# A change to a kernel

A Trainium2 kernel in raw Bass. Each change is traced through the code before it is run; then its result is given, and at the end why.

## The inputs

From the reference program:

~~~python
kernel_name = 'mk_xattn_seq_d2_seqx_r8_a694d0'
~~~

The reference program's inputs, by name, type and shape:

~~~text
x: float32 [16, 256, 128]
ctx_1024: float32 [16, 1601, 128]
mask_BxSxS_ik0: int32 [16, 256, 256]
mask_BxSxS2_if1: int32 [16, 256, 1601]
L0_xattn_sa_wq: float32 [128, 128]
L0_xattn_sa_bq: float32 [128]
L0_xattn_sa_wk: float32 [128, 128]
L0_xattn_sa_bk: float32 [128]
L0_xattn_sa_wv: float32 [128, 128]
L0_xattn_sa_bv: float32 [128]
L0_xattn_sa_wo: float32 [128, 128]
L0_xattn_sa_bo: float32 [128]
L0_xattn_ca_wq: float32 [128, 128]
L0_xattn_ca_bq: float32 [128]
L0_xattn_ca_wk: float32 [128, 128]
L0_xattn_ca_bk: float32 [128]
L0_xattn_ca_wv: float32 [128, 128]
L0_xattn_ca_bv: float32 [128]
L0_xattn_ca_wo: float32 [128, 128]
L0_xattn_ca_bo: float32 [128]
L0_xattn_ln1_g: float32 [128]
L0_xattn_ln1_b: float32 [128]
L0_xattn_ln2_g: float32 [128]
L0_xattn_ln2_b: float32 [128]
L0_xattn_ln3_g: float32 [128]
L0_xattn_ln3_b: float32 [128]
L0_xattn_router_w: float32 [128, 8]
L0_xattn_router_b: float32 [8]
L0_xattn_e_w1: float32 [8, 128, 512]
L0_xattn_e_b1: float32 [8, 512]
L0_xattn_e_w2: float32 [8, 512, 128]
L0_xattn_e_b2: float32 [8, 128]
L1_xattn_norm1_w: float32 [128]
L1_xattn_norm2_w: float32 [128]
L1_xattn_norm3_w: float32 [128]
L1_xattn_sa_wq: float32 [128, 128]
L1_xattn_sa_wk: float32 [128, 128]
L1_xattn_sa_wv: float32 [128, 128]
L1_xattn_sa_wo: float32 [128, 128]
L1_xattn_ca_wq: float32 [128, 128]
L1_xattn_ca_wk: float32 [128, 128]
L1_xattn_ca_wv: float32 [128, 128]
L1_xattn_ca_wo: float32 [128, 128]
L1_xattn_gate_w: float32 [8, 128]
L1_xattn_exp_w1: float32 [8, 512, 128]
L1_xattn_exp_w2: float32 [8, 128, 512]
L1_xattn_sh_w1: float32 [512, 128]
L1_xattn_sh_w2: float32 [128, 512]
~~~

## The kernel

This version passes the check below. Parts that the changes do not touch are left out, as marked.

~~~python
from contextlib import ExitStack
from dataclasses import dataclass, field
import numpy as np
import concourse.bass as bass
from concourse import mybir
F32 = mybir.dt.float32
F32R = mybir.dt.float32r
BF16 = mybir.dt.bfloat16
I32 = mybir.dt.int32
U32 = mybir.dt.uint32
ALU = mybir.AluOpType
ACT = mybir.ActivationFunctionType
AX = mybir.AxisListType.X
B, S, D, SK = 16, 256, 128, 1601
H, HD = 16, 8
P = 128
QT = S // P
HG = 4
NG = H // HG
GR = HG * HD
QROWS = 3 * GR
HP = 32
ROWS = 3 * HD
MROW = ROWS
VW = HD + 1
VCOLS = H * VW
VPAD = HP - VW
E0, E1, FF, TOPK = 8, 8, 512, 2
NF = FF // P
EPS = 1e-5
BIG = 2.0 ** 100
SCALE = float(1.0 / np.sqrt(np.float32(HD)))
KT = 13
KP = 7
BANK = 512
CHUNK = 404
LEAD = 2
CHUNKS = ((0, 399, 798, 1197), (0, 404, 793, 1197))
EXPERT_SLOTS = 2
LAST = 2 * B
def spans(n, step):
    return [(a, min(step, n - a)) for a in range(0, n, step)]
def wide(ap, n):
    return ap.unsqueeze(1).to_broadcast([ap.shape[0], n, ap.shape[1]])
# ... lines 45 to 59 left out
    n: int = 0
    ring: int = 0
    slot: int = 0
    prior: object = None
    beat: list = field(default_factory=list)
    led: bool = False
COST = {"SC": 0.2, "WV": 0.42, "MC": 0.1, "MS": 0.8, "SS": 0.35, "WS": 0.85, "QP": 1.75, "KC": 1.6, "VC": 1.4,
        "EF": 0.87, "ES": 1.8, "OT": 0.9, "OPT": 0.45, "OPM": 0.3, "XT": 0.45, "EBT": 0.3, "EBM": 0.3, "RT": 0.2,
        "NC": 0.45, "NS": 0.45, "SV": 0.5}
LATER = {"XT": 1.5, "RM1": 1.5, "LN1": 1.5, "RM2": 3.5, "LN2": 4.0, "OT": 2.0, "OPT": 1.5, "OPM": 1.0, "RT": 3.0,
         "R2": 3.0, "R3": 3.0, "EBT": 1.5, "EBM": 1.0, "NS": 1.5, "ML": 8.0}
D_RING = ("QP", "SV", "MS", "NS", "MC", "NC", "OT", "OPM", "KC", "VC", "RT", "EBM", "ES")
A_RING = ("XT", "SS", "WS", "SC", "OPT", "EBT", "EF")
def cost_of(item):
    if isinstance(item, list):
        return sum(cost_of(x) for x in item)
    return item.k0 if item.kind == "PAUSE" else COST.get(item.kind, 0.05)
def spaced(steps):
    return [(x, cost_of(x) + (0 if isinstance(x, list) else LATER.get(x.kind, 0))) for x in steps]
def weave(*lists):
    keyed = []
    for which, (begin, end, steps) in enumerate(lists):
        timed = spaced(steps)
        total, done = sum(cost for _, cost in timed), 0.0
        for x, cost in timed:
            keyed.append((begin + (end - begin) * (done + cost_of(x) / 2) / total, which, len(keyed), x))
            done += cost
    return [x for _, _, _, x in sorted(keyed, key=lambda k: k[:3])]
def flat(order):
    out = []
    for x in order:
        out += x if isinstance(x, list) else [x]
    return [x for x in out if x.kind != "PAUSE"]
def beat_of(steps):
    steps[0].beat = steps
    for x in steps[1:]:
        x.led = True
    return steps
def key_tiles(x):
    return [2 * x.i, 2 * x.i + 1] if not x.last else [2 * x.i]
class Plan:
    def __init__(self):
        self.at = {}
        self.waiting, self.ahead = [], []
    def make(self, kind, needs="", **more):
        step = Step(kind, **more)
        step.of = {name: self.at[name] for name in needs.split() if name in self.at}
        return step
    def put(self, name, *args, **more):
        step = self.make(*args, **more)
        self.at[name] = step
        return step
    def pause(self, us):
        return [Step("PAUSE", k0=us)]
    def loads(self, l, p, batch):
        return [self.put("x_in", "LX", "x_in_read", l=l, batch=batch), self.put("ctx", "CL", "ctx_read", batch=batch)]
    def self_masks(self, p, batch):
        out = []
        for i in range(2):
            out += self.mask(p, i, batch)
            self.at["mself"] = out[-1]
            if "ss" in self.at:
                out[-1].of["ss"] = self.at["ss"]
        return out
    def cross_masks(self, p, batch):
        out = []
        for i in range(2, 7):
            out += self.mask(p, i, batch)
            self.at["mcross", p] = out[-1]
        return out
    def mask(self, p, i, batch):
        load = self.put("words", "ML", p=p, i=i, batch=batch)
        if "mask" in self.at:
            load.of["mask"] = self.at["mask"]
        return [load, self.put("mask", "MK", "words", p=p, i=i)]
# ... lines 135 to 183 left out
    def keys(self, l, p):
        out = []
        for c, (k0, kn) in enumerate(spans(SK, 2 * BANK)):
            step = self.put("kl", "KC", "ctx", l=l, c=c, k0=k0, kn=kn, p=p)
            if c == 0:
                step.of.update({("moved", g): self.at.get(("moved", g)) for g in range(NG)})
            out.append(step)
        return out
    def values(self, l, p):
        out = []
        for i in (0, 6, 12):
            out.append(self.put(("vc", p), "VC", "ctx", l=l, i=i, last=i == 12, p=p))
        self.at["ctx_read"] = out[-1]
        return out
    def move_keys(self, g):
        return [self.put(("moved", g), "KD", "kl sc", g=g)]
# ... lines 200 to 214 left out
    def maximum_rows(self, l, p, g):
        return [self.put("nr", "NR", "mc", l=l, p=p, g=g, c=4 if l == 0 else 2),
                self.put(("nc", g), "NC", "nr", l=l, p=p, g=g)]
# ... lines 218 to 237 left out
    def attention(self, t):
        out = []
        for g in range(NG):
            for kp in range(KP):
                ahead = t * NG + g + (1 if kp < KP - LEAD else 2)
                if (kp - (KP - LEAD)) % KP == 0 and ahead < B * 2 * NG:
                    self.ahead = self.maxima(ahead // NG // B, ahead // NG % 2, ahead % NG)
                for pair in (0, 2):
                    sums, steps = self.scores(t // B, t % 2, g, kp, pair)
                    count = 2 if kp == 1 else 1
                    if ahead < B * 2 * NG:
                        steps += [self.ahead.pop(0) for _ in range(count)]
                    out.append(sums + beat_of(steps))
                if kp == KP - LEAD - 1 and ahead < B * 2 * NG:
                    rows = self.maximum_rows(ahead // NG // B, ahead // NG % 2, ahead % NG)
                    out.append(rows[0])
                elif kp == KP - LEAD and ahead - 1 < B * 2 * NG:
                    out.insert(len(out) - 1, rows[1])
            if t + 1 < LAST:
                out += self.move_keys(g)
        return out
    def first_maxima(self):
        out = self.maxima(0, 0, 0)
        out += self.maximum_rows(0, 0, 0)
        self.ahead = self.maxima(0, 0, 1)
        return out + [self.ahead.pop(0) for _ in range(2 * LEAD)]
    def last_sums(self):
        out = []
        while self.waiting:
            out += self.waiting.pop(0)
        return out
    def output(self, l, p):
        out = [self.put("otc", "OT", "wv", l=l, role="e", p=p), self.put("optc", "OPT", "otc", l=l, role="e", p=p),
               self.put("xe", "OPM", "optc", l=l, role="e", p=p)]
        out[-1].of["mid"] = self.at.get(("mid", p))
        out[-1].of["stored"] = self.at.get(("stored", p))
        return out
# ... lines 275 to 313 left out
    def hidden(self, l, p, e):
        out = []
        for half in range(2):
            step = self.put(("hidden", e), "EF", "xeT", l=l, p=p, i=e, c=half)
            step.of["load"] = self.at["load", 0, e]
            out.append(step)
        self.at["free", 0, e % EXPERT_SLOTS] = step
        return out
    def expert_out(self, l, p, e):
        step = self.make("ES", "xe comb", l=l, p=p, i=e)
        step.of["hidden"] = self.at["hidden", e]
        step.of["load"] = self.at["load", 1, e]
        self.at["xe"] = self.at["free", 1, e % EXPERT_SLOTS] = step
        return [step]
    def load_expert(self, l, e, part):
        step = self.put(("load", part, e), "EL", l=l, i=e, j=part)
        step.of["free"] = self.at.get(("free", part, e % EXPERT_SLOTS))
        return [step]
    def store(self, p, batch):
        return [self.put(("stored", p), "ST", "xe", p=p, batch=batch)]
def numbered(order):
    of_kind, rings = {}, {"d": [], "a": []}
    slots = {"d": 2, "a": 3}
    moved, loaded, groups, tanhs = {}, {}, 0, 0
    place = {id(x): i for i, x in enumerate(order)}
    for x in order:
        x.n = of_kind.get(x.kind, 0)
        of_kind[x.kind] = x.n + 1
        ring = "d" if x.kind in D_RING else "a" if x.kind in A_RING else None
        if ring:
            before, size = rings[ring], slots[ring]
            x.ring, x.slot = len(before), len(before) % size
            x.prior = before[-size] if len(before) >= size else None
            before.append(x)
        if x.kind == "KD":
            x.c = moved[x.g] = moved.get(x.g, 0) + 1
        elif x.kind == "EL":
            x.slot = x.i % EXPERT_SLOTS
            x.c = loaded.get((x.j, x.slot), 0)
            loaded[x.j, x.slot] = x.c + 1
        elif x.kind == "WV":
            x.c = groups
            groups += x.last
        elif x.kind == "EF" and x.l == 1:
            x.j, tanhs = tanhs, tanhs + 1
        x.of = {k: v for k, v in x.of.items() if v is not None and id(v) in place}
        assert all(place[id(v)] < place[id(x)] for v in x.of.values()), (x.kind, [v.kind for v in x.of.values()])
    return order
# ... lines 362 to 380 left out
        for g in range(NG):
            side += [(0.5, 0.52, plan.move_keys(g))]
        return flat(weave(*side, (0.75, 1.0, plan.first_maxima())))
    if t == LAST:
        return flat(plan.last_sums() + weave(*side))
    return flat(weave((0, 1, plan.attention(t)), *side))
NAMES = ("d_made", "d_read", "a_made", "a_read", "sums_made", "sums_read", "qx_split", "q_made", "maxima_made",
         "ln_step", "ln_var", "ln_root", "ln_scaled", "scaled", "rm_var", "rm_root", "rm_done", "rt_step", "rt_read", "rt_first",
         "rt_exp", "rt_second", "rt_gate", "rt_done", "bias_added", "silu_done", "key_high", "rows_inverted",
         "masks_made", "x_loaded", "ctx_loaded", "words_loaded")
MOVES = HG * 3
class Count:
    def __init__(self, sem):
        self.sem, self.n = sem, 0
    def mark(self, instruction):
        instruction.then_inc(self.sem, 1)
        self.n += 1
def nth(x):
    return x.n + 1
def in_ring(x):
    return x.ring + 1
def head_rows(j, n):
    return slice(HP * j, HP * j + n)
def probs_of(T, x):
    return T["probs_c"][(x.g * KP + x.i) % 2]
def wait_made(engine, M, x):
    if x.kind in D_RING:
        engine.wait_ge(M["d_read"], in_ring(x))
    elif x.kind in A_RING:
        engine.wait_ge(M["a_read"], in_ring(x))
    elif x.kind == "LX":
        engine.wait_ge(M["x_loaded"], 16 * nth(x))
    elif x.kind == "LN2":
        engine.wait_ge(M["ln_scaled"], nth(x))
    elif x.kind == "RM2":
        engine.wait_ge(M["rm_done"], nth(x))
    elif x.kind == "RS":
        engine.wait_ge(M["bias_added"], nth(x))
def wait_empty(pe, M, x):
    if x.prior:
        pe.wait_ge(M["d_read" if x.kind in D_RING else "a_read"], in_ring(x.prior))
        if x.prior.kind == "EF" and x.prior.l == 1:
            pe.wait_ge(M["silu_done"], x.prior.j + 1)
    return x.slot
def tensor_program(pe, T, M, order):
    for x in order:
        if x.led:
            continue
        if x.kind in D_RING:
            tile = T["d"][wait_empty(pe, M, x)]
        elif x.kind in A_RING:
            tile = T["a"][wait_empty(pe, M, x)]
        if x.kind == "XT":
            source = {"s": T["tmp_s"] if x.l else T["x_in"], "c": T["tmp_s"] if x.l else T["mid"][x.p],
                      "e": T["tmp_e"] if x.l else T["xe"][x.p]}[x.role]
            for made in x.of.values():
                wait_made(pe, M, made)
            for qt in range(QT):
                last = pe.transpose(tile[:, qt * P:(qt + 1) * P], source[:, qt, :], T["ident"][:])
            last.then_inc(M["a_made"], 1)
        elif x.kind == "QP":
            source = T["xT_c" if x.i == 2 else "xT_s"]
            pe.wait_ge(M["a_read"], in_ring(x.of["xc" if x.i == 2 else "xs"]))
            for g in range(NG):
                last = pe.matmul(tile[:, g * S:(g + 1) * S], T["w_pad"][:, x.l, x.i, g, :], source[:], start=True,
                                 stop=True)
            last.then_inc(M["d_made"], 1)
        elif x.kind == "SV":
            pe.wait_ge(M["a_read"], in_ring(x.of["xs"]))
            for kt in range(QT):
                last = pe.matmul(tile[:, kt * VCOLS:(kt + 1) * VCOLS], T["xT_s"][:, kt * P:(kt + 1) * P],
                                 T["w_val"][:, x.l, 0, :], start=True, stop=True)
            last.then_inc(M["d_made"], 1)
        elif x.kind in ("MS", "SS"):
            maxima = [y for y in x.beat if y.kind == "MS"]
            scores = [y for y in x.beat if y.kind == "SS"]
            for y in maxima:
                if y.g == 0 and y.j == 2:
                    pe.wait_ge(M["q_made"], nth(y.of["qs"]))
                    pe.wait_ge(M["q_made"], nth(y.of["ks"]))
                    if "mself" in y.of:
                        pe.wait_ge(M["masks_made"], nth(y.of["mself"]))
                mask = (T["mself_q"] if y.l else T["causal_q"])[:].rearrange("p a b -> p (a b)")
                for h in range(2):
                    pe.matmul(tile[:, h * BANK:(h + 1) * BANK], T["ident_b"][:], mask, start=True, stop=False)
            for y in scores:
                if y is not x:
                    wait_empty(pe, M, y)
                if y.j == 0:
                    pe.wait_ge(M["d_read"], in_ring(y.of["ns"]))
                mask = (T["mself_k"] if y.l else T["causal_k"])[:].rearrange("p a b -> p (a b)")
                pe.matmul(T["a"][y.slot][:], T["ident_b"][:], mask, start=True, stop=False)
# ... lines 473 to 487 left out
        elif x.kind in ("NS", "NC"):
# ... lines 489 to 507 left out
        elif x.kind in ("MC", "SC"):
# ... lines 509 to 523 left out
            for half in range(2):
                for y in scores:
# ... lines 526 to 531 left out
                                     start=not y.l, stop=not y.l or ends)
                    if ends:
                        last.then_inc(M["a_made"], 1)
                for y in maxima[half:half + 1]:
                    d = T["d"][wait_empty(pe, M, y) if y is not x else y.slot]
                    if "q" in y.of:
                        pe.wait_ge(M["q_made"], nth(y.of["q"]))
                    if "moved" in y.of:
                        pe.wait_ge(M["kc_moved", y.g], 16 * MOVES * y.of["moved"].c)
                    for h in range(2):
                        j, k0 = (y.j + h, y.k0) if y.l == 0 else (y.j, y.k0 + h * CHUNK)
                        rows = head_rows(j, ROWS)
                        last = pe.matmul(d[:, h * BANK:h * BANK + CHUNK],
                                         T["qc"][y.p][rows, y.g, y.i * P:(y.i + 1) * P],
                                         T["kc"][rows, y.g, k0:k0 + CHUNK], start=True, stop=True)
                    last.then_inc(M["d_made"], 1)
        elif x.kind == "WV":
            if x.j == 0:
                if "vc" in x.of:
                    pe.wait_ge(M["d_read"], in_ring(x.of["vc"]))
                if x.c >= 2:
                    pe.wait_ge(M["sums_read"], x.c - 1)
            if "sc" in x.of:
                pe.wait_ge(M["a_read"], in_ring(x.of["sc"]))
            acc = T["sums"][:, x.g % 2 * S:(x.g % 2 + 1) * S]
            half = x.j % 2 * S
# ... lines 558 to 591 left out
                last = pe.matmul(tile[:, k0:k0 + kn], T["w_key"][:, x.l, :], T["ctxT"][:, x.k0 + k0:x.k0 + k0 + kn],
                                 start=True, stop=True)
# ... lines 594 to 626 left out
        elif x.kind == "ES":
            load, hid = x.of["load"], T["hidden"][x.i % 2]
            pe.wait_ge(M["expert_loaded", 1, load.slot], 16 * (load.c + 1))
            if x.l == 0:
                pe.wait_ge(M["a_read"], in_ring(x.of["hidden"]))
            else:
                pe.wait_ge(M["silu_done"], x.of["hidden"].j + 1)
            for qt in range(QT):
                for f in range(NF):
                    last = pe.matmul(tile[:, qt * D:(qt + 1) * D], hid[:, f, qt * P:(qt + 1) * P],
                                     T["w_back"][load.slot][:, f * D:(f + 1) * D], start=f == 0, stop=f == NF - 1)
            last.then_inc(M["d_made"], 1)
def vector_program(dve, T, M, order):
    ln, rt = Count(M["ln_step"]), Count(M["rt_step"])
    for x in order:
        tile = T["d"][x.slot] if x.kind in D_RING else None
        rows = T["rows"]
        if x.kind in D_RING:
            dve.wait_ge(M["d_made"], in_ring(x))
        if x.kind == "QP":
            if x.n >= 1:
                dve.wait_ge(M["q_made"], x.n)
            dve.tensor_tensor(T["q_sum"][:], tile[:].rearrange("p (g s) -> p g s", g=NG),
                              T["b_pad"][:, x.l, x.i, :].unsqueeze(2).to_broadcast([P, NG, S]),
                              ALU.add).then_inc(M["d_read"], 1)
        elif x.kind == "SV":
            n = QT * VCOLS
            dve.tensor_tensor(T["vs"][:, 0:n].rearrange("p (k v) -> p k v", k=QT),
                              tile[:, 0:n].rearrange("p (k v) -> p k v", k=QT), wide(T["b_val"][:, x.l, 0, :], QT),
                              ALU.add).then_inc(M["d_read"], 1)
        elif x.kind == "MS":
            maxima = T["nm_s"][:].rearrange("p q (j r) -> p j q r", j=HG)
            dve.tensor_reduce(maxima[:, x.j:x.j + 2, :, MROW], tile[:].rearrange("p (h q k) -> p h q k", h=2, q=QT),
                              AX, ALU.max, negate=True).then_inc(M["d_read"], 1)
        elif x.kind in ("NS", "NC"):
            q = T["qs"] if x.kind == "NS" else T["qc"][x.p]
            dve.tensor_tensor(q[:, x.g, :], tile[:, 0:S], q[:, x.g, :].bitcast(F32), ALU.add).then_inc(M["d_read"], 1)
        elif x.kind == "MC":
            if x.l == 0:
                done = dve.tensor_reduce(T["chunk_max"][:, x.g % 2, x.i, x.j:x.j + 2, x.c],
                                         tile[:].rearrange("p (h n) -> p h n", h=2)[:, :, 0:CHUNK], AX, ALU.max)
            else:
                if "mask" in x.of:
                    dve.wait_ge(M["masks_made"], nth(x.of["mask"]))
                both = tile[:].rearrange("p (h n) -> p h n", h=2)[:, :, 0:CHUNK]
                mask = T["mcross_q"][x.p][:, x.i, x.k0:x.k0 + 2 * CHUNK].rearrange("p (h n) -> p h n", h=2)
# ... lines 673 to 677 left out
            dve.tensor_reduce(T["nm_c"][:].rearrange("p q (j r) -> p q j r", j=HG)[:, :, :, MROW],
                              T["chunk_max"][:, x.g % 2, :, :, 0:x.c], AX, ALU.max, negate=True).then_inc(M["maxima_made"], 1)
# ... lines 680 to 743 left out
        elif x.kind in ("RT", "R2", "R3"):
# ... lines 745 to 755 left out
                    dve.tensor_copy(lg[:], logits).then_inc(M["d_read"], 1)
# ... lines 757 to 797 left out
            dve.tensor_tensor(flat, tile[:, 0:QT * D], flat, ALU.add).then_inc(M["d_read"], 1)
# ... lines 799 to 813 left out
def scalar_program(act, T, M, order):
    for x in order:
        tile = T["a"][x.slot] if x.kind in A_RING else None
        if x.kind in A_RING:
# ... lines 818 to 840 left out
        elif x.kind == "EBT":
            act.activation(T["combT"][:], tile[0:E0, 0:S], ACT.Copy).then_inc(M["a_read"], 1)
        elif x.kind == "EF" and x.l == 0:
            for half in range(2):
                f = 2 * x.c + half
                done = act.activation(T["hidden"][x.i % 2][:, f, :], tile[:, half * S:(half + 1) * S], ACT.Gelu,
                                      bias=T["b_hid"][:, x.i, f:f + 1])
            done.then_inc(M["a_read"], 1)
        elif x.kind == "EF":
            act.activation(T["hidden"][x.i % 2][:, 2 * x.c:2 * x.c + 2, :].rearrange("p a b -> p (a b)"), tile[:],
                           ACT.Tanh, scale=0.5).then_inc(M["a_read"], 1)
def normalized(T, x):
    if x.l == 0:
        return T["mid"][x.p] if x.role == "s" else T["xe"][x.p]
    return T["x_in"] if x.i == 8 else T["mid"][x.p] if x.i == 9 else T["xe"][x.p]
def pool_program(pool, T, M, order):
    scaled = Count(M["scaled"])
    for x in order:
        if x.kind == "QP":
            dest = T["qs"] if x.i == 0 else T["ks"] if x.i == 1 else T["qc"][x.p]
            pool.wait_ge(M["d_read"], in_ring(x))
            pool.tensor_scalar(T["q_high"][:], T["q_sum"][:], T["low_rows"][:, int(x.i == 1):int(x.i == 1) + 1], 1.0,
                               ALU.mult, ALU.mult).then_inc(M["qx_split"], 1)
            pool.wait_ge(M["qx_split"], nth(x))
            pool.tensor_tensor(dest[:], T["q_sum"][:], T["q_high"][:].bitcast(F32),
                               ALU.subtract).then_inc(M["q_made"], 1)
        elif x.kind == "RS":
            value, row = (T["x_in"], 0) if x.role == "s" else (T["mid"][x.p], 1)
            turned = x.of["xs" if x.role == "s" else "xc"]
            for made in x.of.values():
                if made is not turned:
                    wait_made(pool, M, made)
            pool.wait_ge(M["a_made"], in_ring(turned))
            pool.tensor_tensor(value[:], value[:], wide(T["rows"][:, row, :], QT),
                               ALU.add).then_inc(M["bias_added"], 1)
        elif x.kind == "LN1":
            pool.wait_ge(M["ln_var"], nth(x))
            pool.tensor_tensor(T["rstd_" + x.role][:], T["mean_var_" + x.role][:, :, 1], T["halves"][:],
                               ALU.pow).then_inc(M["ln_root"], 1)
        elif x.kind == "LN2":
            value = normalized(T, x)
            mean_var, rstd = T["mean_var_" + x.role], T["rstd_" + x.role]
            pool.wait_ge(M["ln_root"], nth(x))
            for qt in range(QT):
                scaled.mark(pool.tensor_scalar(value[:, qt, :], value[:, qt, :], mean_var[:, qt, 0:1],
                                               rstd[:, qt:qt + 1], ALU.subtract, ALU.mult))
            pool.wait_ge(scaled.sem, scaled.n)
            scaled.mark(pool.tensor_tensor(value[:], value[:], wide(T["rows"][:, x.i, :], QT), ALU.mult))
            pool.wait_ge(scaled.sem, scaled.n)
            pool.tensor_tensor(value[:], value[:], wide(T["rows"][:, x.i + 1, :], QT),
                               ALU.add).then_inc(M["ln_scaled"], 1)
        elif x.kind == "RM1":
            pool.wait_ge(M["rm_var"], QT * nth(x))
            pool.tensor_tensor(T["rstd_" + x.role][:], T["mean_var_" + x.role][:, :, 1], T["halves"][:],
                               ALU.pow).then_inc(M["rm_root"], 1)
        elif x.kind == "RM2":
            value, tmp, rstd = normalized(T, x), T["tmp_" + x.role], T["rstd_" + x.role]
            pool.wait_ge(M["rm_root"], nth(x))
            for qt in range(QT):
                scaled.mark(pool.tensor_scalar(tmp[:, qt, :], value[:, qt, :], rstd[:, qt:qt + 1], 1.0, ALU.mult,
                                               ALU.mult))
            pool.wait_ge(scaled.sem, scaled.n)
            pool.tensor_tensor(tmp[:], tmp[:], wide(T["rows"][:, x.i, :], QT), ALU.mult).then_inc(M["rm_done"], 1)
def sync_program(sp, T, M, order, t, out):
    for x in order:
        if x.kind == "LX":
            source = out if x.l else t["x"]
            if "x_in_read" in x.of:
                sp.wait_ge(M["d_read"], in_ring(x.of["x_in_read"]))
            sp.dma_start(T["x_in"][:], source[bass.ds(x.batch, 1)].rearrange("a (q p) d -> (a p) q d", p=P)
                         ).then_inc(M["x_loaded"], 16)
        elif x.kind == "CL":
            if "ctx_read" in x.of:
                sp.wait_ge(M["d_made"], in_ring(x.of["ctx_read"]))
            sp.dma_start(T["ctxT"][:], t["ctxT"][bass.ds(x.batch, 1)].rearrange("a p n -> (a p) n")
                         ).then_inc(M["ctx_loaded"], 16)
        elif x.kind == "KD":
            sp.wait_ge(M["d_read"], in_ring(x.of["kl"]))
            if "sc" in x.of:
                sp.wait_ge(M["a_made"], in_ring(x.of["sc"]))
            for j in range(HG):
                head = x.g * GR + j * HD
                for part, source in enumerate((T["k_hi"], T["k_lo"], T["k_hi"])):
# ... lines 924 to 926 left out
        elif x.kind == "ML":
# ... lines 928 to 930 left out
            if "mask" in x.of:
                sp.wait_ge(M["masks_made"], nth(x.of["mask"]))
            sp.dma_start(view, mask_source(t, x.i, bass.ds(x.batch, 1))).then_inc(M["words_loaded"], 16)
        elif x.kind == "EL":
            if "free" in x.of:
                sp.wait_ge(M["d_made" if x.j else "a_made"], in_ring(x.of["free"]))
            sp.dma_start(T["w_back" if x.j else "w_in"][x.slot][:],
                         t["experts"][x.l * E0 + x.i, :, x.j * FF:(x.j + 1) * FF]
                         ).then_inc(M["expert_loaded", x.j, x.slot], 16)
        elif x.kind == "ST":
            wait_made(sp, M, x.of["xe"])
            sp.dma_start(out[bass.ds(x.batch, 1)].rearrange("a (q p) d -> (a p) q d", p=P), T["xe"][x.p][:]
                         ).then_inc(M["stored"], 16)
    for g in range(NG):
        moved = [x for x in order if x.kind == "KD" and x.g == g]
        if moved:
            sp.wait_ge(M["kc_moved", g], 16 * MOVES * len(moved))
    for kind, name in (("LX", "x_loaded"), ("CL", "ctx_loaded"), ("ML", "words_loaded"), ("ST", "stored")):
        count = sum(x.kind == kind for x in order)
        if count:
            sp.wait_ge(M[name], 16 * count)
MASK_FULL = SK // P
def mask_tile(T, x):
    if x.i < 2:
        return (T["mself_q"], T["mself_k"])[x.i][:]
    if x.i < 4:
        return T["mcross_q"][x.p][:, x.i - 2:x.i - 1, :]
    if x.i < 6:
        return T["mcross_k"][x.p][:, (x.i - 4) * 6:(x.i - 3) * 6, :]
    return T["mcross_k"][x.p][0:SK - MASK_FULL * P, MASK_FULL:MASK_FULL + 1, :]
def mask_source(t, i, b):
    if i < 2:
        return t[("mself", "mselfT")[i]][b].rearrange("a (q p) k -> (a p) q k", p=P)
    if i < 4:
        return t["mcross"][b, (i - 2) * P:(i - 1) * P, :].rearrange("a p k -> p a k")
    if i < 6:
        return t["mcrossT"][b, (i - 4) * 6 * P:(i - 3) * 6 * P, :].rearrange("a (q p) k -> (a p) q k", p=P)
    return t["mcrossT"][b, MASK_FULL * P:SK, :].rearrange("a p k -> p a k")
def build(nc, t, out):
    with ExitStack() as ctx:
        program(ctx, nc, t, out)
def program(ctx, nc, t, out):
    pe, dve, act, pool, sp = nc.tensor, nc.vector, nc.scalar, nc.gpsimd, nc.sync
    def sb(name, shape, dtype=F32):
        return ctx.enter_context(nc.sbuf_tensor(name, shape, dtype))
    def psum(name, shape):
        return ctx.enter_context(nc.psum_tensor(name, shape, F32))
    def pair(name, shape, dtype=F32):
        return [sb(f"{name}{n}", shape, dtype) for n in range(2)]
    T = {
        "ident": sb("ident", [P, P]), "ident_b": sb("ident_b", [P, P], BF16), "iota": sb("iota", [P, E0]),
        "causal_q": sb("causal_q", [P, QT, S], BF16), "causal_k": sb("causal_k", [P, QT, S], BF16),
        "w_pad": sb("w_pad", [P, 2, 3, NG, P]), "b_pad": sb("b_pad", [P, 2, 3, NG]),
        "low_rows": sb("low_rows", [P, 2]), "w_key": sb("w_key", [P, 2, D]), "w_val": sb("w_val", [P, 2, 2, VCOLS]),
        "w_out": sb("w_out", [P, 2, 2, D]), "b_k": sb("b_k", [P, 2]), "b_val": sb("b_val", [P, 2, 2, VCOLS]),
        "rows": sb("rows", [P, 11, D]), "router": sb("router", [P, 2, E0]), "router_b": sb("router_b", [P, E0]),
        "b_hid": sb("b_hid", [P, E0, NF]), "b_eo": sb("b_eo", [E0, D]), "halves": sb("halves", [P, 2]),
        "ctxT": sb("ctxT", [P, SK]), "k_hi": sb("k_hi", [P, SK], F32R), "k_lo": sb("k_lo", [P, SK], F32R),
        "mask_words": sb("mask_words", [P, SK], I32), "kc": sb("kc", [P, NG, SK], F32R),
        "vc": pair("vc", [P, KT * VCOLS + VPAD]), "vs": sb("vs", [P, QT * VCOLS + VPAD]),
        "qs": sb("qs", [P, NG, S], F32R), "ks": sb("ks", [P, NG, S], F32R), "qc": pair("qc", [P, NG, S], F32R),
        "q_sum": sb("q_sum", [P, NG, S]), "q_high": sb("q_high", [P, NG, S], F32R),
        "mself_q": sb("mself_q", [P, QT, S], BF16), "mself_k": sb("mself_k", [P, QT, S], BF16),
        "mcross_q": pair("mcross_q", [P, QT, SK], BF16), "mcross_k": pair("mcross_k", [P, KT, S], BF16),
        "probs_c": pair("probs_c", [P, HG, BANK]), "probs_s": sb("probs_s", [P, HG, BANK]),
        "hidden": pair("hidden", [P, NF, S]), "w_in": pair("w_in", [P, FF]),
        "w_back": pair("w_back", [P, NF * D]),
        "o_s": sb("o_s", [P, NG, S]), "o_c": sb("o_c", [P, NG, S]),
        "nm_s": sb("nm_s", [P, QT, P]), "nm_c": sb("nm_c", [P, QT, P]), "chunk_max": sb("chunk_max", [P, 2, QT, HG, 4]),
# ... lines 1000 to 1008 left out
    for role in "se":
        T["stats_" + role] = sb("stats_" + role, [P, QT, 6])
        T["mean_var_" + role] = sb("mean_var_" + role, [P, QT, 2])
        T["rstd_" + role] = sb("rstd_" + role, [P, QT])
        T["rden_" + role] = sb("rden_" + role, [P, QT, H])
    M = {name: ctx.enter_context(nc.semaphore(name)) for name in NAMES + ("stored",)}
    for g in range(NG):
        M["kc_moved", g] = ctx.enter_context(nc.semaphore(f"kc_moved{g}"))
    for n in range(EXPERT_SLOTS):
        for part in range(2):
            M["expert_loaded", part, n] = ctx.enter_context(nc.semaphore(f"expert_loaded{part}{n}"))
    set_up, cleared, placed = (ctx.enter_context(nc.semaphore(n)) for n in ("set_up", "cleared", "placed"))
    loads = ("ident", "iota", "w_key", "w_val", "w_out", "b_k", "b_val", "rows", "router", "router_b", "b_hid", "b_eo",
             "halves")
    w_split = [values[:, 0:3 * NG * QROWS].rearrange("p (n g r) -> p n g r", n=3, g=NG) for values in T["vc"]]
    for name in loads:
        sp.dma_start(T[name][:], t[name]).then_inc(set_up, 16)
    for n, name in enumerate(("causal_q", "causal_k")):
        sp.dma_start(T["probs_c"][n][:, 0:QT, 0:S], t[name]).then_inc(set_up, 16)
    for l in range(2):
        sp.dma_start(w_split[l], t["w_split"][:, l]).then_inc(set_up, 16)
    for tile in (T["b_pad"], T["low_rows"], T["w_pad"], T["nm_s"], T["nm_c"]):
        dve.memset(tile[:], 0.0)
    dve.memset(T["vs"][:], 0.0)
    for values in T["vc"]:
        dve.memset(values[:, (KT - 1) * VCOLS:], 0.0)
    dve.memset(T["q_sum"][:], 1.0)
    dve.memset(T["k_hi"][:].bitcast(F32), 1.0).then_inc(cleared, 1)
    dve.wait_ge(cleared, 1)
    dve.wait_ge(set_up, 16 * (len(loads) + 4))
    dve.tensor_copy(T["causal_q"][:], T["probs_c"][0][:, 0:QT, 0:S])
    dve.tensor_copy(T["causal_k"][:], T["probs_c"][1][:, 0:QT, 0:S])
    dve.tensor_copy(T["ident_b"][:], T["ident"][:])
    for part in range(3):
        for l, n in ((0, 0), (0, 1), (0, 2), (1, 0), (1, 1), (1, 2)):
            split = w_split[l][:, n, :, part * GR:(part + 1) * GR]
            padded = T["w_pad"][:, l, n].rearrange("p g (j r) -> p g j r", j=HG)[:, :, :, part * HD:(part + 1) * HD]
            copied = dve.tensor_copy(padded, split.rearrange("p g (j r) -> p g j r", j=HG))
    copied.then_inc(cleared, 1)
    sp.wait_ge(cleared, 1)
    moves = 0
    for j in range(HG):
        for part in range(3):
            rows = slice(HP * j + part * HD, HP * j + (part + 1) * HD)
            sp.dma_start(T["b_pad"][rows], t["b_q"][part * GR + j * HD:part * GR + (j + 1) * HD]).then_inc(placed, 16)
        for which, part in ((0, 2), (1, 1)):
            rows = slice(HP * j + part * HD, HP * j + (part + 1) * HD)
            sp.dma_start(T["low_rows"][rows, which:which + 1], T["q_sum"][0:HD, 0, 0:1]).then_inc(placed, 16)
        moves += 5
    for l in range(2):
        sp.dma_start(T["b_pad"][MROW:P:HP, l, 1, :], T["q_sum"][0:HG, 0, 0:NG]).then_inc(placed, 16)
        moves += 1
    sp.wait_ge(cleared, 2)
    for g in range(NG):
        sp.dma_start(T["kc"][MROW:P:HP, g, :].bitcast(F32), T["k_hi"][0:HG, :].bitcast(F32)).then_inc(placed, 16)
        moves += 1
    sp.wait_ge(placed, 16 * moves)
    def restart():
        nc.all_engine_barrier()
        for n, sem in enumerate(M.values()):
            (sp, pool, act, dve)[n % 4].sem_clear(sem)
        nc.all_engine_barrier()
    def run(order):
        tensor_program(pe, T, M, order)
        vector_program(dve, T, M, order)
        scalar_program(act, T, M, order)
        pool_program(pool, T, M, order)
        sync_program(sp, T, M, order, t, out)
    plan = Plan()
    def rounds(first, last):
        order = []
        for now in range(first, last + 1):
            order += round_of(plan, now)
        run(numbered(order))
# ... lines 1083 to 1086 left out
def kernel(**inputs):
# ... lines 1088 to 1091 left out
    def layer(n):
        return lambda name: a[f"L{n}_xattn_{name}"]
    l0, l1 = layer(0), layer(1)
    zero = np.zeros(D, f32)
    def values(w):
        padded = np.zeros((D, H, VW), f32)
        padded[:, :, :HD] = w.reshape(D, H, HD)
        return padded.reshape(D, VCOLS)
    def value_bias(b):
        padded = np.ones((H, VW), f32)
        padded[:, :HD] = b.reshape(H, HD)
        return np.broadcast_to(padded.reshape(1, VCOLS), (P, VCOLS))
    def thrice(w):
        return np.repeat(w.reshape(D, NG, 1, GR), 3, axis=2).reshape(D, NG, QROWS)
    def row_bias(b):
        return np.tile(b.reshape(NG, GR).T, (3, 1))
    tri = np.tril(np.ones((S, S), bool))
    causal = np.where(tri, f32(0), f32(-BIG)).astype(f32)
    def tiles(m):
        return m.reshape(QT, P, S).transpose(1, 0, 2)
    def expert(w1, w2):
        return np.concatenate([w1, w2.reshape(NF, P, D).transpose(1, 0, 2).reshape(P, NF * D)], axis=1)
    w1s = [l0("e_w1")[e] for e in range(E0)] + [l1("exp_w1")[e].T for e in range(E1)] + [l1("sh_w1").T]
    w2s = [l0("e_w2")[e] for e in range(E0)] + [l1("exp_w2")[e].T for e in range(E1)] + [l1("sh_w2").T]
    arrays = {
# ... lines 1117 to 1123 left out
        "head_sel": np.tile(np.kron(np.eye(HG, dtype=f32), np.ones((HD, 1), f32)), (3, 1)),
# ... lines 1125 to 1153 left out
    t = {k: nc.dram_tensor(f"in_{k}", v.shape, mybir.dt.from_np(v.dtype), kind="ExternalInput").ap()
         for k, v in arrays.items()}
    out = nc.dram_tensor("out_x", (B, S, D), F32, kind="ExternalOutput").ap()
# ... lines 1157 to 1160 left out
~~~

## The check

Each version is built for the chip and then run in the instruction-level simulator with its race detector on. The run must end, and the outputs must be finite and agree with the reference within bounds. A version can fail by a data race, a semaphore race, a deadlock, NaN or inf, wrong values, a read of memory that it has not written, or a refusal by the build. The simulator fills memory that was never written with NaN and refuses most reads of bytes that still belong to an earlier tile.

## Change 1, to the kernel above

~~~diff
--- before.py
+++ after.py
@@ -63,10 +63,10 @@
     prior: object = None
     beat: list = field(default_factory=list)
     led: bool = False
-COST = {"SC": 0.2, "WV": 0.42, "MC": 0.1, "MS": 0.8, "SS": 0.35, "WS": 0.85, "QP": 1.75, "KC": 1.6, "VC": 1.4,
+COST = {"SC": 0.2, "WV": 0.42, "MC": 0.1, "MS": 0.8, "SS": 0.35, "WS": 0.85, "QP": 0.45, "KC": 1.6, "VC": 1.4,
         "EF": 0.87, "ES": 1.8, "OT": 0.9, "OPT": 0.45, "OPM": 0.3, "XT": 0.45, "EBT": 0.3, "EBM": 0.3, "RT": 0.2,
         "NC": 0.45, "NS": 0.45, "SV": 0.5}
-LATER = {"XT": 1.5, "RM1": 1.5, "LN1": 1.5, "RM2": 3.5, "LN2": 4.0, "OT": 2.0, "OPT": 1.5, "OPM": 1.0, "RT": 3.0,
+LATER = {"QP": 3.0, "XT": 1.5, "RM1": 1.5, "LN1": 1.5, "RM2": 3.5, "LN2": 4.0, "OT": 2.0, "OPT": 1.5, "OPM": 1.0, "RT": 3.0,
          "R2": 3.0, "R3": 3.0, "EBT": 1.5, "EBM": 1.0, "NS": 1.5, "ML": 8.0}
 D_RING = ("QP", "SV", "MS", "NS", "MC", "NC", "OT", "OPM", "KC", "VC", "RT", "EBM", "ES")
 A_RING = ("XT", "SS", "WS", "SC", "OPT", "EBT", "EF")
@@ -334,7 +334,7 @@
 def numbered(order):
     of_kind, rings = {}, {"d": [], "a": []}
     slots = {"d": 2, "a": 3}
-    moved, loaded, groups, tanhs = {}, {}, 0, 0
+    moved, loaded, made, query, groups, tanhs = {}, {}, {}, None, 0, 0
     place = {id(x): i for i, x in enumerate(order)}
     for x in order:
         x.n = of_kind.get(x.kind, 0)
@@ -347,6 +347,9 @@
             before.append(x)
         if x.kind == "KD":
             x.c = moved[x.g] = moved.get(x.g, 0) + 1
+        elif x.kind == "QP":
+            x.c = made[x.i] = made.get(x.i, 0) + 1
+            x.of["prior"], query = query, x
         elif x.kind == "EL":
             x.slot = x.i % EXPERT_SLOTS
             x.c = loaded.get((x.j, x.slot), 0)
@@ -384,11 +387,12 @@
     if t == LAST:
         return flat(plan.last_sums() + weave(*side))
     return flat(weave((0, 1, plan.attention(t)), *side))
-NAMES = ("d_made", "d_read", "a_made", "a_read", "sums_made", "sums_read", "qx_split", "q_made", "maxima_made",
+NAMES = ("d_made", "d_read", "a_made", "a_read", "sums_made", "sums_read", "q_high", "maxima_made",
          "ln_step", "ln_var", "ln_root", "ln_scaled", "scaled", "rm_var", "rm_root", "rm_done", "rt_step", "rt_read", "rt_first",
          "rt_exp", "rt_second", "rt_gate", "rt_done", "bias_added", "silu_done", "key_high", "rows_inverted",
          "masks_made", "x_loaded", "ctx_loaded", "words_loaded")
 MOVES = HG * 3
+QMOVES = (NG * HG * 3 + 1, NG * HG * 3, NG * HG * 3 + 1)
 class Count:
     def __init__(self, sem):
         self.sem, self.n = sem, 0
@@ -441,10 +445,8 @@
         elif x.kind == "QP":
             source = T["xT_c" if x.i == 2 else "xT_s"]
             pe.wait_ge(M["a_read"], in_ring(x.of["xc" if x.i == 2 else "xs"]))
-            for g in range(NG):
-                last = pe.matmul(tile[:, g * S:(g + 1) * S], T["w_pad"][:, x.l, x.i, g, :], source[:], start=True,
-                                 stop=True)
-            last.then_inc(M["d_made"], 1)
+            pe.matmul(tile[:, 0:S], T["w_query"][:, x.l, x.i, :], source[:], start=True,
+                      stop=True).then_inc(M["d_made"], 1)
         elif x.kind == "SV":
             pe.wait_ge(M["a_read"], in_ring(x.of["xs"]))
             for kt in range(QT):
@@ -456,8 +458,8 @@
             scores = [y for y in x.beat if y.kind == "SS"]
             for y in maxima:
                 if y.g == 0 and y.j == 2:
-                    pe.wait_ge(M["q_made"], nth(y.of["qs"]))
-                    pe.wait_ge(M["q_made"], nth(y.of["ks"]))
+                    pe.wait_ge(M["q_moved", 0], 16 * QMOVES[0] * y.of["qs"].c)
+                    pe.wait_ge(M["q_moved", 1], 16 * QMOVES[1] * y.of["ks"].c)
                     if "mself" in y.of:
                         pe.wait_ge(M["masks_made"], nth(y.of["mself"]))
                 mask = (T["mself_q"] if y.l else T["causal_q"])[:].rearrange("p a b -> p (a b)")
@@ -535,7 +537,7 @@
                 for y in maxima[half:half + 1]:
                     d = T["d"][wait_empty(pe, M, y) if y is not x else y.slot]
                     if "q" in y.of:
-                        pe.wait_ge(M["q_made"], nth(y.of["q"]))
+                        pe.wait_ge(M["q_moved", 2], 16 * QMOVES[2] * y.of["q"].c)
                     if "moved" in y.of:
                         pe.wait_ge(M["kc_moved", y.g], 16 * MOVES * y.of["moved"].c)
                     for h in range(2):
@@ -644,11 +646,13 @@
         if x.kind in D_RING:
             dve.wait_ge(M["d_made"], in_ring(x))
         if x.kind == "QP":
-            if x.n >= 1:
-                dve.wait_ge(M["q_made"], x.n)
-            dve.tensor_tensor(T["q_sum"][:], tile[:].rearrange("p (g s) -> p g s", g=NG),
-                              T["b_pad"][:, x.l, x.i, :].unsqueeze(2).to_broadcast([P, NG, S]),
-                              ALU.add).then_inc(M["d_read"], 1)
+            bias = T["b_query"][:, x.l, x.i:x.i + 1]
+            if "prior" in x.of:
+                dve.wait_ge(M["q_moved", x.of["prior"].i], 16 * QMOVES[x.of["prior"].i] * x.of["prior"].c)
+            dve.tensor_scalar(T["q_hi"][:], tile[:, 0:S], bias, None, ALU.add).then_inc(M["q_high"], 1)
+            dve.wait_ge(M["q_high"], nth(x))
+            dve.scalar_tensor_tensor(out=T["q_lo"][:], in0=tile[:, 0:S], scalar=bias, in1=T["q_hi"][:].bitcast(F32),
+                                     op0=ALU.add, op1=ALU.subtract).then_inc(M["d_read"], 1)
         elif x.kind == "SV":
             n = QT * VCOLS
             dve.tensor_tensor(T["vs"][:, 0:n].rearrange("p (k v) -> p k v", k=QT),
@@ -856,15 +860,7 @@
 def pool_program(pool, T, M, order):
     scaled = Count(M["scaled"])
     for x in order:
-        if x.kind == "QP":
-            dest = T["qs"] if x.i == 0 else T["ks"] if x.i == 1 else T["qc"][x.p]
-            pool.wait_ge(M["d_read"], in_ring(x))
-            pool.tensor_scalar(T["q_high"][:], T["q_sum"][:], T["low_rows"][:, int(x.i == 1):int(x.i == 1) + 1], 1.0,
-                               ALU.mult, ALU.mult).then_inc(M["qx_split"], 1)
-            pool.wait_ge(M["qx_split"], nth(x))
-            pool.tensor_tensor(dest[:], T["q_sum"][:], T["q_high"][:].bitcast(F32),
-                               ALU.subtract).then_inc(M["q_made"], 1)
-        elif x.kind == "RS":
+        if x.kind == "RS":
             value, row = (T["x_in"], 0) if x.role == "s" else (T["mid"][x.p], 1)
             turned = x.of["xs" if x.role == "s" else "xc"]
             for made in x.of.values():
@@ -914,6 +910,19 @@
                 sp.wait_ge(M["d_made"], in_ring(x.of["ctx_read"]))
             sp.dma_start(T["ctxT"][:], t["ctxT"][bass.ds(x.batch, 1)].rearrange("a p n -> (a p) n")
                          ).then_inc(M["ctx_loaded"], 16)
+        elif x.kind == "QP":
+            sp.wait_ge(M["d_read"], in_ring(x))
+            dest = T["qs"] if x.i == 0 else T["ks"] if x.i == 1 else T["qc"][x.p]
+            for j in range(HG):
+                for part, source in enumerate((T["q_hi"], T["q_lo"] if x.i == 1 else T["q_hi"],
+                                               T["q_hi"] if x.i == 1 else T["q_lo"])):
+                    for g in range(NG):
+                        head = g * GR + j * HD
+                        rows = slice(HP * j + part * HD, HP * j + (part + 1) * HD)
+                        sp.dma_start(dest[rows, g, :].bitcast(F32), source[head:head + HD, :].bitcast(F32)
+                                     ).then_inc(M["q_moved", x.i], 16)
+            if x.i != 1:
+                sp.dma_start(dest[MROW:P:HP, :, :].bitcast(F32), T["none"][0:HG, :, :]).then_inc(M["q_moved", x.i], 16)
         elif x.kind == "KD":
             sp.wait_ge(M["d_read"], in_ring(x.of["kl"]))
             if "sc" in x.of:
@@ -941,6 +950,9 @@
             wait_made(sp, M, x.of["xe"])
             sp.dma_start(out[bass.ds(x.batch, 1)].rearrange("a (q p) d -> (a p) q d", p=P), T["xe"][x.p][:]
                          ).then_inc(M["stored"], 16)
+    for i in range(3):
+        moved = [x for x in order if x.kind == "QP" and x.i == i]
+        sp.wait_ge(M["q_moved", i], 16 * QMOVES[i] * len(moved))
     for g in range(NG):
         moved = [x for x in order if x.kind == "KD" and x.g == g]
         if moved:
@@ -980,8 +992,8 @@
     T = {
         "ident": sb("ident", [P, P]), "ident_b": sb("ident_b", [P, P], BF16), "iota": sb("iota", [P, E0]),
         "causal_q": sb("causal_q", [P, QT, S], BF16), "causal_k": sb("causal_k", [P, QT, S], BF16),
-        "w_pad": sb("w_pad", [P, 2, 3, NG, P]), "b_pad": sb("b_pad", [P, 2, 3, NG]),
-        "low_rows": sb("low_rows", [P, 2]), "w_key": sb("w_key", [P, 2, D]), "w_val": sb("w_val", [P, 2, 2, VCOLS]),
+        "w_query": sb("w_query", [P, 2, 3, D]), "b_query": sb("b_query", [P, 2, 3]),
+        "w_key": sb("w_key", [P, 2, D]), "w_val": sb("w_val", [P, 2, 2, VCOLS]),
         "w_out": sb("w_out", [P, 2, 2, D]), "b_k": sb("b_k", [P, 2]), "b_val": sb("b_val", [P, 2, 2, VCOLS]),
         "rows": sb("rows", [P, 11, D]), "router": sb("router", [P, 2, E0]), "router_b": sb("router_b", [P, E0]),
         "b_hid": sb("b_hid", [P, E0, NF]), "b_eo": sb("b_eo", [E0, D]), "halves": sb("halves", [P, 2]),
@@ -989,7 +1001,7 @@
         "mask_words": sb("mask_words", [P, SK], I32), "kc": sb("kc", [P, NG, SK], F32R),
         "vc": pair("vc", [P, KT * VCOLS + VPAD]), "vs": sb("vs", [P, QT * VCOLS + VPAD]),
         "qs": sb("qs", [P, NG, S], F32R), "ks": sb("ks", [P, NG, S], F32R), "qc": pair("qc", [P, NG, S], F32R),
-        "q_sum": sb("q_sum", [P, NG, S]), "q_high": sb("q_high", [P, NG, S], F32R),
+        "q_hi": sb("q_hi", [P, S], F32R), "q_lo": sb("q_lo", [P, S], F32R), "none": sb("none", [HG, NG, S]),
         "mself_q": sb("mself_q", [P, QT, S], BF16), "mself_k": sb("mself_k", [P, QT, S], BF16),
         "mcross_q": pair("mcross_q", [P, QT, SK], BF16), "mcross_k": pair("mcross_k", [P, KT, S], BF16),
         "probs_c": pair("probs_c", [P, HG, BANK]), "probs_s": sb("probs_s", [P, HG, BANK]),
@@ -1012,6 +1024,8 @@
         T["rstd_" + role] = sb("rstd_" + role, [P, QT])
         T["rden_" + role] = sb("rden_" + role, [P, QT, H])
     M = {name: ctx.enter_context(nc.semaphore(name)) for name in NAMES + ("stored",)}
+    for i in range(3):
+        M["q_moved", i] = ctx.enter_context(nc.semaphore(f"q_moved{i}"))
     for g in range(NG):
         M["kc_moved", g] = ctx.enter_context(nc.semaphore(f"kc_moved{g}"))
     for n in range(EXPERT_SLOTS):
@@ -1025,38 +1039,31 @@
         sp.dma_start(T[name][:], t[name]).then_inc(set_up, 16)
     for n, name in enumerate(("causal_q", "causal_k")):
         sp.dma_start(T["probs_c"][n][:, 0:QT, 0:S], t[name]).then_inc(set_up, 16)
+    b_groups = T["tmp_e"][:, 0, 0:2 * 3 * NG].rearrange("p (l n g) -> p l n g", l=2, n=3)
+    for g in range(NG):
+        sp.dma_start(b_groups[g * GR:(g + 1) * GR], t["b_q"][0:GR]).then_inc(set_up, 16)
     for l in range(2):
         sp.dma_start(w_split[l], t["w_split"][:, l]).then_inc(set_up, 16)
-    for tile in (T["b_pad"], T["low_rows"], T["w_pad"], T["nm_s"], T["nm_c"]):
+    for tile in (T["none"], T["nm_s"], T["nm_c"]):
         dve.memset(tile[:], 0.0)
     dve.memset(T["vs"][:], 0.0)
     for values in T["vc"]:
         dve.memset(values[:, (KT - 1) * VCOLS:], 0.0)
-    dve.memset(T["q_sum"][:], 1.0)
     dve.memset(T["k_hi"][:].bitcast(F32), 1.0).then_inc(cleared, 1)
     dve.wait_ge(cleared, 1)
-    dve.wait_ge(set_up, 16 * (len(loads) + 4))
+    dve.wait_ge(set_up, 16 * (len(loads) + NG + 4))
     dve.tensor_copy(T["causal_q"][:], T["probs_c"][0][:, 0:QT, 0:S])
     dve.tensor_copy(T["causal_k"][:], T["probs_c"][1][:, 0:QT, 0:S])
     dve.tensor_copy(T["ident_b"][:], T["ident"][:])
-    for part in range(3):
-        for l, n in ((0, 0), (0, 1), (0, 2), (1, 0), (1, 1), (1, 2)):
-            split = w_split[l][:, n, :, part * GR:(part + 1) * GR]
-            padded = T["w_pad"][:, l, n].rearrange("p g (j r) -> p g j r", j=HG)[:, :, :, part * HD:(part + 1) * HD]
-            copied = dve.tensor_copy(padded, split.rearrange("p g (j r) -> p g j r", j=HG))
+    for g in range(NG):
+        dve.tensor_copy(T["b_query"][g * GR:(g + 1) * GR], b_groups[g * GR:(g + 1) * GR, :, :, g])
+    for l, n in ((0, 0), (0, 1), (0, 2), (1, 0), (1, 1), (1, 2)):
+        copied = dve.tensor_copy(T["w_query"][:, l, n].rearrange("p (g r) -> p g r", g=NG), w_split[l][:, n, :, 0:GR])
     copied.then_inc(cleared, 1)
     sp.wait_ge(cleared, 1)
     moves = 0
-    for j in range(HG):
-        for part in range(3):
-            rows = slice(HP * j + part * HD, HP * j + (part + 1) * HD)
-            sp.dma_start(T["b_pad"][rows], t["b_q"][part * GR + j * HD:part * GR + (j + 1) * HD]).then_inc(placed, 16)
-        for which, part in ((0, 2), (1, 1)):
-            rows = slice(HP * j + part * HD, HP * j + (part + 1) * HD)
-            sp.dma_start(T["low_rows"][rows, which:which + 1], T["q_sum"][0:HD, 0, 0:1]).then_inc(placed, 16)
-        moves += 5
-    for l in range(2):
-        sp.dma_start(T["b_pad"][MROW:P:HP, l, 1, :], T["q_sum"][0:HG, 0, 0:NG]).then_inc(placed, 16)
+    for g in range(NG):
+        sp.dma_start(T["ks"][MROW:P:HP, g, :].bitcast(F32), T["k_hi"][0:HG, 0:S].bitcast(F32)).then_inc(placed, 16)
         moves += 1
     sp.wait_ge(cleared, 2)
     for g in range(NG):
~~~

### Trace

1. Hunks in order.
 - `COST`/`LATER`: QP weights for the weave.
 - `numbered`: QP gains `c`, counted per `i`, and `of["prior"]`.
 - `NAMES`: `qx_split` and `q_made` leave, `q_high` enters. `QMOVES = (49, 48, 49)`.
 - PE QP: one matmul into `tile[:, 0:S]` from `w_query`.
 - PE MS and MC waits move to `q_moved`.
 - DVE QP: `q_hi`, then `q_lo`.
 - Pool QP: removed.
 - SP QP: DMAs from `q_hi`, `q_lo` and `none` into `qs`, `ks` and `qc`. Drains at the end of SP.
 - Tiles: `w_pad`, `b_pad`, `low_rows`, `q_sum` and `q_high` leave. `w_query`, `b_query`, `q_hi`, `q_lo` and `none` enter.
 - Set-up: `b_groups` in `tmp_e`, new copies, MROW rows of `ks` by DMA.

2. Counts. For `i` = 0, the loops give HG 4 × 3 parts × NG 4 = 48 DMAs, plus one from `none`, so 49. For `i` = 1 the extra DMA is skipped, so 48. Each adds 16, so the first `qs` is complete at 784 and the first `ks` at 768, and the c-th at c times that. `x.c = made.get(x.i, 0) + 1` starts at 1. These are full counts, as the Trainium skill's DMA page requires. The three semaphores sit in `M`, so `restart` clears them, and SP drains them at its end. Even 32 QPs of one kind reach 25088. Counts close.

3. Can `q_hi` be overwritten while SP still moves it? DVE first runs `dve.wait_ge(M["q_moved", x.of["prior"].i], ...)` for the whole previous QP of any kind. The first QP has `prior` None, dropped by the later `if v is not None`. SP reads after `d_read`, which the second DVE instruction increments, and that one waits on `q_high` for the first. Closed. SP, PE and DVE all walk one order, and prior QPs stand earlier in it, so this chain has no cycle.

4. Is the destination still being read by PE when SP writes? SP waits `d_read` of this QP, which follows `d_made` of its matmul. The TensorE page states that matmuls complete in program order, so older matmuls that stand before this QP are done. DVE's older NS or NC updates precede it on DVE through the same `d_read` count. Closed on the printed lines.

5. Are the operands legal? `scalar_tensor_tensor` has one PSUM tensor, one SBUF tensor and a `[P,1]` scalar, within the one-PSUM-input limit. The matmul output is 256 fp32 columns, half a bank. The `b_query` copies start at partitions 0, 32, 64 and 96. Closed.

6. Set-up bytes. `b_groups` uses 24 columns of `tmp_e`; four DMAs add NG to the `set_up` count, and `len(loads) + NG + 4` matches (13 + 4 + 2 causal + 2 split). `w_split[l][:, n, :, 0:GR]` holds the first of three copies made by `thrice`, giving 4 × 32 = 128 columns. `none` is zeroed before `cleared` rises, and `ks` row MROW takes ones from `k_hi`, whose memset carries the `cleared` increment. Closed.

7. Are the values placed where the old code put them? For `j` = 0, part 0, `g` = 1: head = 32, so rows 32:40 of `q_hi` go to rows 0:8 of `dest[:, 1, :]`. For q the parts are hi, hi, lo; for k they are hi, lo, hi. The products are hi·hi, hi·lo and lo·hi, as with `kc`. The values close.

8. Which partitions of `qs` now get written? `slice(HP * j + part * HD, HP * j + (part + 1) * HD)` gives, for `j` = 0, rows 0:8, 8:16 and 16:24; for `j` = 1, rows 32:56; for `j` = 3, rows 96:120. `dest[MROW:P:HP]` gives rows 24, 56, 88 and 120. Rows 25 to 31, 57 to 63, 89 to 95 and 121 to 127 receive nothing, 28 partitions in all. The removed Pool code wrote `dest[:]`, all 128 partitions, where those rows were zero from zeroed `w_pad` and `b_pad`.

9. Does anything read those rows? The scores shown for MC take `head_rows(j, ROWS)`, 24 rows, so they do not. The unchanged NS/NC code on DVE does: `dve.tensor_tensor(q[:, x.g, :], tile[:, 0:S], q[:, x.g, :].bitcast(F32), ALU.add)`. It spans every partition of `qs` or `qc[p]`, and its third operand includes rows 25 to 31.

10. Could set-up fill them? The memset list is now `none`, `nm_s`, `nm_c`, then `vs`, the tails of `vc`, and `k_hi`. `placed` DMAs go to `ks` MROW and `kc` MROW only. `qs` and `qc` are tiles of their own, and no printed line before the first NS writes the 28 rows. Some lines of `program` are left out, amid the tile dictionary and after `rounds`; the verdict rests on the printed set-up. Not closed: the first NS or NC reads 28 partitions × 256 fp32 of memory never written, which the simulator holds as NaN, and would write NaN back there.

11. `ks` has the same gap, but no printed instruction reads it over all partitions; the left-out score lines are not judged. `kc` has the gap in both versions, and its printed reads are by head rows.

12. Weighing. Semaphores, reuse and values hold. The read in step 9 is certain on every schedule, at the first NS or NC add into `qs` or `qc`. NaN would also appear there, but its origin is the unwritten read, met first. The forecast is a failure as a read of unwritten memory.

Verdict before the run: it reads memory that it has not written, or goes out of bounds (chance of passing: 6 in 100).

### Result

The version read memory that it had not written, or went out of bounds.

~~~text
RuntimeError: Attempt to read data for sbuf tensor qs (id: 32) accessed memory that's partially uninitialized
~~~

## Trying a fix

Steps 8 to 10 found it. The message names qs, whose 28 unwritten partitions the whole-tile NS add reads; its id 32 only labels the tensor. Zeros are needed there and in both qc tiles; ks shares the gap. Set-up memsets before `cleared` reach each reader once.

~~~diff
--- before.py
+++ after.py
@@ -1047,4 +1047,6 @@
     for tile in (T["none"], T["nm_s"], T["nm_c"]):
         dve.memset(tile[:], 0.0)
+    for tile in (T["qs"], T["ks"], T["qc"][0], T["qc"][1]):
+        dve.memset(tile[:].bitcast(F32), 0.0)
     dve.memset(T["vs"][:], 0.0)
     for values in T["vc"]:
~~~

The gap rows start at zero, and later QP moves leave them alone, so each NS or NC add has written operands. The memsets precede the `cleared` increment that SP awaits before placing ones in `ks`, and no count or tile size changes. The remaining risk is a race or wrong value in the new DMA path that the early stop hid, perhaps involving left-out score lines. The traced waits make that less likely. Chance of passing: 84 in 100.

The patched version passed the check.

The run confirms that zeros written at set-up let the whole check pass; the patched version was not run on a chip. This cures the fault: the pad rows hold defined zeros before the first add reads them. It gives up no part of the change and costs four memsets at set-up. No run tested `qc` or `ks` alone. The printed NC add reads `qc` over all partitions just as the NS add reads `qs`, so the code calls for the `qc` memsets; the `ks` one has no printed whole-tile reader, and its need is not shown.

## Why change 1 failed

The deciding rule, that a version can fail by a read of memory that it has not written, comes from the check. Before the change, Pool's whole-tile write to `dest[:]` gave the pad rows zeros at every projection, so the adds on DVE had written operands throughout.

Chip (not run): the add works partition by partition, so stale bits would stay in the pad rows, and the printed cross-maximum matmul reads `head_rows(j, ROWS)` only. The score matmuls that also use these tiles are partly left out, so harm is unclear.

The trace in hindsight. The trace reached the real cause; steps 8 and 9 decided it. Recounted: 784 and 768 for the first `qs` and `ks`, 25088 for 32 of a kind, 24 columns of `b_groups`, 13 + 4 + 4 set-up loads; all hold. Step 10 rested on the printed set-up, with lines of `program` left out; the failing result settles that `qs` was not wholly written there. Step 11 left the `ks` reads open, and neither run settles them. The NaN mentioned in step 12 was not reached, since the read itself was refused. The order closed in steps 3 and 4 gets support from the patched version, in the simulator only.

To carry over. When a full-tile compute write is replaced by DMAs into row slices, list the partitions the slices miss and check them against every remaining reader that takes the whole partition range, read-modify-write adds included.
